# A change to a kernel

A Trainium2 kernel in raw Bass. Each change is traced through the code before it is run; then its result is given, and at the end why.

## The inputs

From the reference program:

~~~python
kernel_name = 'mk_audio_tower_d2_tok_audfeat512_r4_019aff'
~~~

The reference program's inputs, by name, type and shape:

~~~text
x: float32 [32, 500, 64]
L0_tok_weight: float32 [128, 192]
L0_tok_bias: float32 [1, 128]
L0_attn_theta_log: float32 [256]
L0_attn_nu_log: float32 [256]
L0_attn_gamma_log: float32 [256]
L0_attn_B_re: float32 [256, 128]
L0_attn_B_im: float32 [256, 128]
L0_attn_C_re: float32 [128, 256]
L0_attn_C_im: float32 [128, 256]
L0_attn_D: float32 [128, 128]
L0_ffn_gate_weight: float32 [16, 128]
L0_ffn_w1: float32 [16, 512, 128]
L0_ffn_w2: float32 [16, 128, 512]
L1_attn_Wq: float32 [128, 128]
L1_attn_Wk: float32 [128, 128]
L1_attn_Wv: float32 [128, 128]
L1_attn_Wo: float32 [128, 128]
L1_attn_idx_sample: int32 [38]
L1_ffn_w1: float32 [64, 128, 256]
L1_ffn_b1: float32 [64, 256]
L1_ffn_w2: float32 [64, 256, 128]
L1_ffn_b2: float32 [64, 128]
L1_ffn_router_w: float32 [128, 64]
L1_ffn_router_b: float32 [64]
~~~

## The kernel

This version passes the check below. Parts that the changes do not touch are left out, as marked.

~~~python
from contextlib import ExitStack
import concourse.bass as bass
from concourse import mybir
ALU = mybir.AluOpType
ACT = mybir.ActivationFunctionType
X = mybir.AxisListType.X
F32 = mybir.dt.float32
F16 = mybir.dt.float16
BF16 = mybir.dt.bfloat16
I32 = mybir.dt.int32
U32 = mybir.dt.uint32
B, L, D = 32, 166, 128
T = B * L
HALF = L // 2
NT = 2 * B
CH = 2 * L
NC = T // CH
# ... lines 18 to 24 left out
HC = FF1 // 128
NH, DH = 8, 16
NS = 38
NU = 25
HG = 4
GE, NG = 16, 4
# ... lines 31 to 33 left out
WB = 896
# ... lines 35 to 39 left out
SENT = -2.0e38
MARK = -3.0e38
CUT = -2.5e38
# ... lines 43 to 60 left out
STEP = 4
# ... lines 62 to 66 left out
class RecurrenceTables:
    def __init__(self, nc, k, ctx):
        def sb(name, shape, dt=F32):
            return ctx.enter_context(nc.sbuf_tensor(f"lru_{name}", shape, dt))
        self.nc, self.k = nc, k
        self.par = sb("par", [128, 3, 2])
        self.w_b = sb("w_b", [128, 2, HID])
        self.w_cr = sb("w_cr", [128, 2, 2, 128])
        self.w_d = sb("w_d", [128, 128])
        self.ex = sb("ex", [128, 7, 4])
        self.bits = sb("bits", [128, 4], I32)
        self.mag = sb("mag", [128, 4])
        self.ph = sb("ph", [128, 5, 2])
        self.time = sb("time", [128, TIMES])
        self.ang = sb("ang", [128, 4, 2, TIMES])
        self.powers = sb("powers", [128, 2, STEP])
        self.gamma = sb("gamma", [128, 2])
        self.factor = sb("factor", [128, 3, 2, STEP + 1])
        self.work = sb("work", [128, 2, STEP, 128])
        self.w_out = sb("w_out", [128, STEP + 1, 2, 2, 128])
        self.b_turned = sb("b_turned", [128, 2, 3, 128])
        self.on_diag = sb("on_diag", [128, 2, 2, STEP, 128])
        self.w_in = sb("w_in", [128, 2, 2, STEP, 128])
        self.lags = sb("lags", [128, STEP, 128])
        self.decay = sb("decay", [128, 2, GC])
        self.par_in = k.semaphore("lru_par_in")
        self.weights_in = k.semaphore("lru_weights_in")
        self.time_made = k.semaphore("lru_time_made")
        self.step = k.semaphore("lru_table_step")
        self.sine = k.semaphore("lru_sine")
        self.b_product = k.semaphore("lru_b_product")
        self.factors_made = k.semaphore("lru_factors_made")
        self.diag_made = k.semaphore("lru_diagonals_made")
        self.gammas = k.semaphore("lru_gammas_made")
        self.out_made = k.semaphore("lru_out_tables_made")
        self.done = k.semaphore("lru_tables_ready")
# ... lines 103 to 109 left out
    def pool_time(self):
        g = self.nc.gpsimd
        g.iota(self.time[:, 0:LC], [[STEP, LC]], base=STEP, channel_multiplier=0,
               allow_small_or_imprecise_dtypes=True).then_inc(self.time_made, 1)
        g.iota(self.time[:, LC:], [[1, STEP - 1]], base=1, channel_multiplier=0,
               allow_small_or_imprecise_dtypes=True).then_inc(self.time_made, 1)
    def pool_diagonals(self, pool, ident):
        pool.wait_ge(self.factors_made, 1)
        shape = [128, 2 * STEP, 128]
        for m in range(2):
            factor = self.factor[:, m, :, 0:STEP]
            for p in range(2):
                self.nc.gpsimd.tensor_tensor(self.on_diag[:, m, p], ident.unsqueeze(1).broadcast_to([128, STEP, 128]),
                                             factor[:, p].unsqueeze(2).broadcast_to([128, STEP, 128]), ALU.mult).then_inc(self.diag_made, 1)
# ... lines 124 to 130 left out
    def act_turned_inputs(self, act):
        act.wait_ge(self.gammas, 1)
        act.wait_ge(self.b_product, 1)
        for p in range(2):
            turned = self.k.bank[:, 7, 2 * p * 128:(2 * p + 2) * 128]
            self.nc.scalar.activation(self.b_turned[:, p, 0:2].rearrange("p q d -> p (q d)"), turned, ACT.Copy,
                                      scale=self.par[:, 2, p:p + 1]).then_inc(self.done, 1)
            self.nc.scalar.activation(self.b_turned[:, p, 2], turned[:, 128:], ACT.Copy, scale=self.gamma[:, p:p + 1]).then_inc(self.done, 1)
# ... lines 139 to 142 left out
    def dve_tables(self, dve, made, count):
# ... lines 144 to 147 left out
        def step(ins):
            n[0] += 1
            ins.then_inc(self.step, 1)
            dve.wait_ge(self.step, n[0])
# ... lines 152 to 173 left out
        both = par[:, 0:2, :].rearrange("p a b -> p (a b)")
# ... lines 175 to 196 left out
        dve.wait_ge(made, count)
# ... lines 198 to 207 left out
    def dve_out_tables(self, dve):
        v, work, w_out, w_cr, factor = self.nc.vector, self.work, self.w_out, self.w_cr, self.factor
        n = [0]
        for p in range(2):
# ... lines 212 to 215 left out
            for q, (x, y) in enumerate(((f_re, f_im), (f_neg, f_re))):
# ... lines 217 to 219 left out
                v.tensor_tensor(work[:, 1], c_im, y, ALU.mult).then_inc(self.out_made, 1)
                dve.wait_ge(self.out_made, n[0] + 1)
                v.tensor_tensor(w_out[:, 1:, p, q], work[:, 0], work[:, 1], ALU.subtract).then_inc(self.out_made, 1)
                n[0] += 2
def constants_and_tokens(nc, k, x, w_tok, bias, tables):
    with ExitStack() as ctx:
# ... lines 226 to 234 left out
        blank = k.semaphore("const_blank")
        made = k.semaphore("const_made")
# ... lines 237 to 239 left out
        def _(sp):
# ... lines 241 to 243 left out
            for p in range(parts):
                cols = slice(p * per * CH, (p + 1) * per * CH)
                sp.dma_start(xs[:, :, cols], x[:, :, cols]).then_inc(x_in[p], 16)
# ... lines 247 to 249 left out
        def _(pool):
            g = nc.gpsimd
            tables.pool_time()
            g.memset(k.ident[:], 0.0).then_inc(blank, 1)
# ... lines 254 to 257 left out
            g.memset(k.ones[:], 1.0).then_inc(made, 1)
# ... lines 259 to 261 left out
            g.affine_select(out=k.ident[:], in_=k.ident[:], compare_op=ALU.not_equal, fill=1.0, base=0,
                            pattern=[[-1, 128]], channel_multiplier=1).then_inc(made, 1)
            g.affine_select(out=k.sel[:], in_=k.sel[:], compare_op=ALU.not_equal, fill=1.0 / SCL, base=0,
                            pattern=[[-1, E0 + 1], [0, 128]], channel_multiplier=1).then_inc(blank, 1)
            g.affine_select(out=k.hm[:], in_=k.hm[:], compare_op=ALU.is_ge, fill=0.0, base=0,
                            pattern=[[-DH, NH]], channel_multiplier=1).then_inc(blank, 1)
            pool.wait_ge(blank, 5)
            g.affine_select(out=k.sel[:], in_=k.sel[:], compare_op=ALU.not_equal, fill=1.0 / SCL, base=-E1,
                            pattern=[[-1, E0 + 1], [0, 128]], channel_multiplier=1).then_inc(made, 1)
            g.affine_select(out=k.hm[:], in_=k.hm[:], compare_op=ALU.is_ge, fill=0.0, base=DH - 1,
                            pattern=[[DH, NH]], channel_multiplier=-1).then_inc(made, 1)
# ... lines 273 to 304 left out
def norm_statistics(nc, k, name, table, pieces=None, width=CH, tile=HALF, count=NC):
    tiles = count * (width // tile)
    with ExitStack() as ctx:
# ... lines 308 to 314 left out
        step = k.semaphore(f"{name}_step")
# ... lines 316 to 326 left out
        def chunks(eng, work, ahead=1):
            looped = (count // DEEP - ahead) * DEEP
            with eng.Fori(0, looped // DEEP) as i:
                for j in range(DEEP):
                    work(DEEP * i + j, j)
            for c in range(looped, count):
                work(c, c % DEEP)
        @block.tensor
        def _(pe):
# ... lines 336 to 339 left out
            def work(c, j):
                if not isinstance(c, int) or c + AHEAD < count:
                    means(c + AHEAD, (j + AHEAD) % DEEP)
                pe.wait_ge(squared, c + 1)
                for q in range(width // tile):
                    last = nc.tensor.matmul(k.bank[0:tile, DEEP, bass.ds(c * (width // tile) + q, 1)],
                                            sq[:, j, q * tile:(q + 1) * tile], k.mean_w[:, 0:1], start=True, stop=True)
                last.then_inc(var, 1)
# ... lines 348 to 351 left out
        def _(dve):
# ... lines 353 to 358 left out
            dve.wait_ge(var, count + DEEP)
# ... lines 360 to 380 left out
def recurrence(nc, k, tables):
    a = k.a
    with ExitStack() as ctx:
        def sb(name, shape, dt=F32):
            return ctx.enter_context(nc.sbuf_tensor(f"lru_{name}", shape, dt))
        def sem(name):
            return k.semaphore(f"lru_{name}")
# ... lines 388 to 413 left out
        turned = sem("ends_turned")
# ... lines 415 to 428 left out
        def _(sp):
            sp.wait_ge(zeros_made, 1)
            sp.dma_start(k.slots.rearrange("(p n) d -> p n d", p=128),
                         zeros[:].unsqueeze(1).broadcast_to([128, NST * ST // 128, 2 * 128])).then_inc(k.zeroed, 16)
# ... lines 433 to 452 left out
        def _(act):
# ... lines 454 to 457 left out
            def widen(n):
                j, cols = n % 2, slice(n * piece, (n + 1) * piece)
                act.wait_ge(raw_in[j], 16 * (n // 2 + 1))
                sc.activation(w0_first[:, cols], wst[:, j, :], ACT.Copy).then_inc(w_high, 1)
# ... lines 462 to 469 left out
        def _(dve):
# ... lines 471 to 476 left out
            def normed(c):
# ... lines 478 to 487 left out
                v.tensor_tensor(out[:, :, LC - 1, 0:L - whole], x[:, :, whole:], r[:, :, whole:], ALU.mult).then_inc(u_ready, 1)
            def state_part(g, p):
# ... lines 490 to 494 left out
                v.tensor_tensor(by_step(va[:]), pair, tab(cos, p), ALU.mult).then_inc(turned, 1)
                v.tensor_tensor(by_step(vb[:]), pair, tab(sin, p), ALU.mult).then_inc(turned, 1)
                dve.wait_ge(turned, 2 * m + 2)
# ... lines 498 to 522 left out
            def split(n):
                cols = slice(n * piece, (n + 1) * piece)
# ... lines 525 to 558 left out
        def _(pe):
# ... lines 560 to 579 left out
            def step_ends(g):
                pe.wait_ge(u_ready, PERG * (g + 1))
                for p in range(2):
                    if g:
                        pe.wait_ge(turned, 2 * (2 * (g - 1) + p) + 2)
# ... lines 585 to 630 left out
class Normed:
    def __init__(self, nc, k, ctx, name, width=CH, tile=HALF):
        self.nc, self.k = nc, k
        self.width, self.tile, self.tiles = width, tile, width // tile
        self.diag = ctx.enter_context(nc.sbuf_tensor(f"{name}_diag", [128, 2, self.tiles, tile], F32))
        self.ut = ctx.enter_context(nc.sbuf_tensor(f"{name}_ut", [128, 2, width], F32))
        self.diag_ready = k.semaphore(f"{name}_diag_ready")
        self.spread = k.semaphore(f"{name}_rstd_spread")
        self.u_ready = k.semaphore(f"{name}_u_ready")
    def pool_diagonal(self, pool, c, j):
        k, shape = self.k, [128, self.tiles, self.tile]
        pool.wait_ge(self.spread, c + 1)
        self.nc.gpsimd.tensor_tensor(
            self.diag[:, j], k.ident[:, 0:self.tile].unsqueeze(1).broadcast_to(shape),
            k.rstd[:, bass.ts(c, self.tiles)].unsqueeze(2).broadcast_to(shape), ALU.mult).then_inc(self.diag_ready, 1)
# ... lines 646 to 655 left out
def first_mixture(nc, k):
    a = k.a
    with ExitStack() as ctx:
        def sb(name, shape, dt=F32):
            return ctx.enter_context(nc.sbuf_tensor(f"m0_{name}", shape, dt))
        def sem(name):
            return k.semaphore(f"m0_{name}")
# ... lines 663 to 677 left out
        before = sb("before", [128, 128], F16)
# ... lines 679 to 700 left out
        made = sem("made")
# ... lines 702 to 707 left out
        counted = sem("counted")
# ... lines 709 to 712 left out
        turned = sem("weights_turned")
# ... lines 714 to 745 left out
        def _(pool):
# ... lines 747 to 751 left out
            g.iota(line[:], [[1, NST]], base=0, channel_multiplier=0, allow_small_or_imprecise_dtypes=True).then_inc(made, 1)
            g.iota(eline[:], [[1, E0]], base=0, channel_multiplier=0, allow_small_or_imprecise_dtypes=True).then_inc(made, 1)
            pool.wait_ge(made, 6)
            g.memset(going[:, :, 0:1], 0.0).then_inc(made, 1)
            g.affine_select(out=before[:], in_=before[:], compare_op=ALU.is_ge, fill=0.0, base=-1,
                            pattern=[[1, 128]], channel_multiplier=-1).then_inc(made, 1)
# ... lines 758 to 766 left out
        def _(act):
            sc = nc.scalar
            sc.activation(gi[:, 0:128], k.ident[:], ACT.Copy).then_inc(gate_in, 1)
# ... lines 770 to 779 left out
            for c in range(NCW):
                act.wait_ge(turned, c + 1)
# ... lines 782 to 787 left out
        def _(dve):
            v = nc.vector
            n = [0]
            def link(ins):
                n[0] += 1
                ins.then_inc(s, 1)
                dve.wait_ge(s, n[0])
# ... lines 795 to 821 left out
            v.memset(mask[T - (NTW - 1) * TW:, :, NTW - 1:], 0.0).then_inc(counted, 1)
            dve.wait_ge(counted, 1)
# ... lines 824 to 831 left out
            count, whole, ends, start = few[:, 0], few[:, 1], few[:, 2], few[:, 3]
# ... lines 833 to 873 left out
        def _(pe):
# ... lines 875 to 884 left out
            pe.wait_ge(counted, 1)
# ... lines 886 to 891 left out
            for c in range(NCW):
# ... lines 893 to 896 left out
                last.then_inc(turned, 1)
            pe.wait_ge(rt_ready, NCW)
            pe.wait_ge(owners, 1)
            pe.wait_ge(k.w0_split, NC)
# ... lines 901 to 918 left out
                                    start=(x == 0 and f == 0), stop=(x == E0 - 1 and f == FC - 1))
            last.then_inc(y_ready, 1)
            pe.wait_ge(y_kept, 1)
            for c in range(NCW):
# ... lines 923 to 928 stand in the diff
        def sb(name, shape, dt=F32):
            return ctx.enter_context(nc.sbuf_tensor(f"at_{name}", shape, dt))
        def sem(name):
            return k.semaphore(f"at_{name}")
        GR = HG * NU
        q_all = k.weights[0:HALF, 1].bitcast(F32).rearrange("p a b -> p (a b)").rearrange("p (n d) -> p n d", n=NT)
        kt_all = k.hc
        v_all = sb("v_all", [HALF, NT, 128])
# ... lines 937 to 944 stand in the diff
        step = sem("choose_step")
        step_pe = sem("choose_product")
        with ExitStack() as first:
            def sb1(name, shape, dt=F32):
                return first.enter_context(nc.sbuf_tensor(f"at_{name}", shape, dt))
            norm = Normed(nc, k, first, "at")
            ut = norm.ut
            w_qk = sb1("w_qk", [128, 3, 128])
            qt = sb1("qt", [128, 2, CH])
            kx = sb1("kx", [HALF, 2, 4, 128])
            idx = sb1("idx", [HALF, NS], I32)
            pos = sb1("pos", [HALF, 3, NS])
            line = sb1("line", [HALF, 2])
            pick = sb1("pick", [HALF, 2, NS + 1])
            ksm = sb1("ksm", [128, 2, NH, NS + 1])
# ... lines 960 to 969 stand in the diff
            kt_copied = sem("kt_copied")
            tok_ready = sem("token_major_ready")
            kx_copied = sem("k_copied")
# ... lines 973 to 978 left out
            block = first.enter_context(nc.Block())
            def exists(c):
                return not isinstance(c, int) or 0 <= c < NC
            def chunks(eng, work):
                for c in range(2):
                    work(c, c)
                with eng.Fori(1, NC // 2 - 1) as i:
                    for j in range(2):
# ... lines 987 to 992 stand in the diff
            def _(sp):
                for q, name in enumerate(("wq", "wv", "wk")):
                    sp.dma_start(w_qk[:, q], a[name]).then_inc(small_in, 16)
                sp.dma_start(w_o[:], a["wo"]).then_inc(small_in, 16)
                sp.dma_start(idx[:], a["idx"].partition_broadcast(HALF)).then_inc(small_in, 16)
                k.expert_weights.sync_pieces(sp, *PIECES_SAMPLE)
            @block.gpsimd
            def _(pool):
                g = nc.gpsimd
                g.iota(line[:], [[HALF, 2]], base=0, channel_multiplier=1,
                       allow_small_or_imprecise_dtypes=True).then_inc(made, 1)
                first, end = PIECES_SAMPLE
                for c in range(NC):
# ... lines 1006 to 1013 stand in the diff
                                pattern=[[-1, 128], [0, NU]], channel_multiplier=1).then_inc(made, 1)
            @block.scalar
            def _(act):
                def work(c, j):
                    act.wait_ge(qt_ready, c + 1)
                    if exists(c - 2):
                        act.wait_ge(sc_ready, 4 * (c - 1))
                    nc.scalar.activation(qt[:, j], k.bank[:, 2, 0:CH], ACT.Copy).then_inc(q_copied, 1)
                    act.wait_ge(kt_ready, c + 1)
                    nc.scalar.activation(kt_all[:, chunk(c)], k.bank[:, 3, 0:CH], ACT.Copy).then_inc(kt_copied, 1)
                    if exists(c - 2):
                        act.wait_ge(ks_ready, 2 * (c - 1))
                    for q in range(4):
                        act.wait_ge(tok_ready, 4 * c + q + 1)
                        for m, dst in enumerate((q_all[:, bass.ds(4 * c + q, 1), :].rearrange("p a b -> p (a b)"),
                                                 v_all[:, bass.ds(4 * c + q, 1), :].rearrange("p a b -> p (a b)"),
                                                 kx[:, j, q])):
                            last = nc.scalar.activation(dst, k.bank[0:HALF, 4 + q % 2, m * 128:(m + 1) * 128], ACT.Copy)
                        last.then_inc(kx_copied, 1)
                chunks(act, work)
                act.wait_ge(step_pe, 1)
                nc.scalar.activation(v_mean[:], k.bank[:, 2, 0:B], ACT.Copy, scale=1.0 / L)
            @block.vector
            def _(dve):
                v = nc.vector
                n = [0]
                def link(ins):
                    n[0] += 1
                    ins.then_inc(step, 1)
                    dve.wait_ge(step, n[0])
                norm.dve_start(dve)
                def normed(c, j):
# ... lines 1046 to 1050 left out
                    v.tensor_reduce(u_sum[:, bass.ts(c, 2)], ut[:, j].rearrange("p (b l) -> p b l", b=2), X,
                                    ALU.add).then_inc(u_summed, 1)
                def work(c, j):
                    for b in range(2):
                        dve.wait_ge(ks_ready, 2 * c + 2)
                        if exists(c - 1):
# ... lines 1057 to 1062 stand in the diff
                            normed(c + 2, j)
                        sc = score_bank(j, q).rearrange("p (h s) -> p h s", h=NH)
                        dve.wait_ge(sc_ready, m + 1)
                        v.tensor_reduce(peak[:, q % 2], sc[:, :, 0:NS], X, ALU.max).then_inc(peaked, 1)
# ... lines 1067 to 1072 stand in the diff
                dve.wait_ge(made, 1)
                link(v.tensor_copy(pos[:, 0], idx[:]))
                link(v.tensor_scalar(pos[:, 1], pos[:, 0], 0.0, float(L), ALU.is_lt, ALU.mult))
                link(v.tensor_tensor(pos[:, 2], pos[:, 0], pos[:, 1], ALU.add))
                link(v.tensor_scalar(pos[:, 0], pos[:, 2], 0.0, float(L - 1), ALU.max, ALU.min))
                for q in range(2):
                    link(v.tensor_scalar(pick[:, q, 0:NS], pos[:, 0], line[:, q:q + 1], None, ALU.is_equal))
# ... lines 1080 to 1116 stand in the diff
                def query(c, j):
                    pe.wait_ge(norm.u_ready, c + 1)
                    if exists(c - 1):
                        pe.wait_ge(q_copied, c)
                    t.matmul(k.bank[:, 2, 0:CH], w_qk[:, 0], ut[:, j], start=True, stop=True).then_inc(qt_ready, 1)
                def key(c, j):
                    if exists(c - 1):
                        pe.wait_ge(kt_copied, c)
                    t.matmul(k.bank[:, 3, 0:CH], w_qk[:, 2], ut[:, j], start=True, stop=True).then_inc(kt_ready, 1)
                def token_major(c, j, q):
                    if q >= 2 or exists(c - 1):
                        pe.wait_ge(kx_copied, 4 * c + q - 1)
                    t.matmul(k.bank[0:HALF, 4 + q % 2, 0:384], ut[:, j, q * HALF:(q + 1) * HALF],
                             w_qk[:].rearrange("p a b -> p (a b)"), start=True, stop=True).then_inc(tok_ready, 1)
                def samples(c, j, b):
# ... lines 1132 to 1134 left out
                    for half in range(2):
                        last = t.matmul(k.bank[:, 6, b * 64:b * 64 + NS + 1], kx[:, j, 2 * b + half], pick[:, half],
                                        start=(half == 0), stop=(half == 1))
                    last.then_inc(ks_ready, 1)
                def sampled_scores(c, j, q):
                    pe.wait_ge(ks_masked, 2 * c + q // 2 + 1)
                    pe.wait_ge(q_copied, c + 1)
                    if q >= 2 or q and exists(c - 1):
                        pe.wait_ge(measured, 4 * c + q - 1)
                    t.matmul(score_bank(j, q), qt[:, j, q * HALF:(q + 1) * HALF],
                             ksm[:, q // 2].rearrange("p a b -> p (a b)"), start=True, stop=True).then_inc(sc_ready, 1)
# ... lines 1146 to 1151 stand in the diff
                        key(c + 1, 1 - j)
                    if exists(c + 2):
                        if exists(c - 1):
                            pe.wait_ge(measured, 4 * c - 1)
                        norm.pe_spread(pe, c + 2, j)
                    for q in range(4):
                        if ahead:
                            token_major(c + 1, 1 - j, q)
                        sampled_scores(c, j, q)
                for j in range(2):
                    norm.pe_spread(pe, j, j)
                pe.wait_ge(small_in, 80)
                query(0, 0)
# ... lines 1165 to 1188 stand in the diff
        def sem(name):
# ... lines 1190 to 1198 stand in the diff
        qm = sb("qm", [128, 2, NR])
        nmax = sb("nmax", [GR, 2, 2])
        prob = sb("prob", [GR, 2, 2, L])
        tot = sb("tot", [GR, 2, 2, 2])
# ... lines 1203 to 1209 stand in the diff
        staged = sem("q_staged")
        gathered = sem("q_gathered")
        qmask = sem("q_masked")
        scored = sem("scored")
# ... lines 1214 to 1217 left out
        turned = sem("prob_turned")
# ... lines 1219 to 1225 left out
        block = ctx.enter_context(nc.Block())
        def batches(eng, step):
            for x in range(U):
                step(x, x)
            with eng.Fori(1, B // U) as i:
                for x in range(U):
                    step(U * i + x, x)
        def exists(b):
            return not isinstance(b, int) or 0 <= b < B
        @block.sync
        def _(sp):
# ... lines 1237 to 1254 stand in the diff
            s = nc.scalar
            def exponentials(b, x):
                if not exists(b):
                    return
                act.wait_ge(maxed, b + 1)
                if exists(b - 2):
                    act.wait_ge(turned, b - 1)
                for g in range(2):
                    s.activation(prob[:, x % 2, g], k.bank[0:GR, 2, g * L:(g + 1) * L], ACT.Exp, bias=nmax[:, x % 2, g:g + 1],
                                 accum_out=tot[:, x % 2, 0, g:g + 1]).then_inc(expd, 1)
            def turned_copy(b, x):
                if not exists(b):
                    return
                act.wait_ge(turned, b + 1)
                if exists(b - 2):
                    act.wait_ge(pv_ready, b - 1)
                s.activation(pt[:, x % 2].rearrange("p a b -> p (a b)"), k.bank[0:HALF, 3, 0:4 * GR], ACT.Copy).then_inc(pt_ready, 1)
            def output_copy(b, x):
# ... lines 1273 to 1277 left out
                s.activation(ot[:, x % 2], k.bank[:, 5, 0:L], ACT.Identity, bias=v_mean[:, bass.ds(b, 1)]).then_inc(ot_ready, 1)
            def step(b, x):
                if exists(b):
                    if exists(b - 2):
                        act.wait_ge(gathered, b - 1)
                    s.activation(qs[:, x % 2], q_all[:, bass.ts(b, 2), :], ACT.Copy).then_inc(staged, 1)
                exponentials(b - 1, x - 1)
                turned_copy(b - 1, x - 1)
                output_copy(b - 2, x - 2)
            batches(act, step)
            exponentials(B - 1, B - 1)
            turned_copy(B - 1, B - 1)
            output_copy(B - 2, B - 2)
            output_copy(B - 1, B - 1)
# ... lines 1292 to 1298 stand in the diff
            v.tensor_reduce(urow[:, 4:5], urow[:, 0:4], X, ALU.add).then_inc(prep, 1)
            dve.wait_ge(prep, 4)
            v.tensor_scalar(urow[:, 0:1], urow[:, 4:5], 1.0, None, ALU.add).then_inc(prep, 1)
            dve.wait_ge(prep, 5)
            def one_hots(b, x):
# ... lines 1304 to 1306 left out
                if exists(b - U):
                    dve.wait_ge(scat, b - U + 1)
                v.tensor_scalar(oht[:, x % U], k.bank[0:GR, 0, 0:2 * L].rearrange("p (g l) -> p g l", g=2), urow[0:GR, 0:1], None,
# ... lines 1310 to 1312 left out
                for half in range(2):
                    v.tensor_tensor(oh[:, x % 2, half].rearrange("p (h u) -> p h u", h=NH),
                                    rank_t[:, half, bass.ts(b, NH)].unsqueeze(2).broadcast_to([HALF, NH, NU]),
                                    uline[:].unsqueeze(1).broadcast_to([HALF, NH, NU]), ALU.is_equal).then_inc(onehot, 1)
            def head_mask(b, x):
# ... lines 1318 to 1322 left out
                v.tensor_tensor(qm[:, x % 2].rearrange("p (h u) -> p h u", h=NH), k.bank[:, 1, 0:NR].rearrange("p (h u) -> p h u", h=NH),
                                hmu[:].unsqueeze(2).broadcast_to([128, NH, NU]), ALU.mult).then_inc(qmask, 1)
# ... lines 1325 to 1332 left out
            def normalise(b, x):
# ... lines 1334 to 1338 left out
                for g in range(2):
                    v.tensor_scalar(prob[:, x % 2, g], prob[:, x % 2, g], tot[:, x % 2, 1, g:g + 1], -1.0 / L, ALU.mult,
                                    ALU.add).then_inc(normed, 1)
            def value_mask(b, x):
# ... lines 1343 to 1347 left out
                v.tensor_tensor(pv[:, x % 2], k.bank[0:GR, 4, 0:256].rearrange("p (g d) -> p g d", g=2),
                                hmt[:].rearrange("p g h d -> p g (h d)"), ALU.mult).then_inc(pv_masked, 1)
            def residual(b, x):
# ... lines 1351 to 1353 left out
                v.tensor_tensor(k.h[:, bass.ts(b, L)], k.h[:, bass.ts(b, L)], k.bank[:, 7, 0:L], ALU.add).then_inc(added, 1)
            def step(b, x):
                one_hots(b, x)
                maxima(b - 1, x - 1)
                value_mask(b - 2, x - 2)
# ... lines 1359 to 1371 stand in the diff
                for g in range(2):
                    last = t.matmul(k.bank[0:GR, 0, g * L:(g + 1) * L], expand[:, bass.ds(at, 1), g].rearrange("p a b -> p (a b)"),
                                    rank[:, gb], start=True, stop=True)
                last.then_inc(rows, 1)
            def gather(b, x):
# ... lines 1377 to 1380 left out
                for half in range(2):
                    last = t.matmul(k.bank[:, 1, 0:NR], qs[:, x % 2, half], oh[:, x % 2, half], start=(half == 0), stop=(half == 1))
                last.then_inc(gathered, 1)
            def score(b, x):
# ... lines 1385 to 1389 left out
                for g in range(2):
                    last = t.matmul(k.bank[0:GR, 2, g * L:(g + 1) * L], qm[:, x % 2, g * GR:(g + 1) * GR],
                                    kt_all[:, bass.ts(b, L)], start=True, stop=True)
                last.then_inc(scored, 1)
            def turn(b, x):
# ... lines 1395 to 1404 left out
                last.then_inc(turned, 1)
# ... lines 1406 to 1426 left out
            def project(b, x):
# ... lines 1428 to 1432 left out
                t.matmul(k.bank[:, 7, 0:L], w_o[:], ot[:, x % 2], start=True, stop=True).then_inc(proj, 1)
            def step(b, x, following):
                score(b - 1, x - 1)
                values(b - 2, x - 2)
                gather(b, x)
                project(b - 3, x - 3)
                if following:
                    rank_rows(b + 1, *following)
                turn(b - 1, x - 1)
                scatter(b - 2, x - 2)
            half_b = B // 2
            passes = half_b // U
            def one_pass(i, half, last=False):
                for x in range(U):
                    following = (half, U * i + (x + 1 - half * half_b))
                    if last and x == U - 1:
                        following = (1, 0) if half == 0 else None
                    step(U * i + x, x, following)
            rank_rows(0, 0, 0)
# ... lines 1452 to 1457 stand in the diff
            one_pass(2 * passes - 1, 1, last=True)
            for b in range(B, B + 3):
                score(b - 1, b - 1)
# ... lines 1461 to 1464 left out
PIECES = 4
PIECE = GE * HC * 128 // PIECES
GROUP = 2 * PIECES
PIECES_N3, PIECES_SAMPLE, PIECES_ATTEND, PIECES_N4 = (0, 5), (5, 19), (19, 29), (29, NG * GROUP)
class ExpertWeights:
    def __init__(self, nc, k, ctx):
        def sb(name, shape, dt=F32):
            return ctx.enter_context(nc.sbuf_tensor(f"ew_{name}", shape, dt))
        self.nc, self.k = nc, k
        self.raw = sb("raw", [128, 2, PIECE])
        self.left = sb("left", [128, PIECE])
        self.made = sb("made", [128, 2, 2, PIECE], F16)
        self.raw_in = [k.semaphore(f"ew_raw_in{p}") for p in range(2)]
        self.rounded = k.semaphore("ew_rounded")
        self.raw_read = k.semaphore("ew_raw_read")
        self.widened = k.semaphore("ew_widened")
        self.split = k.semaphore("ew_split")
    def place(self, n):
        mat, cols = n % GROUP // PIECES, slice(n % PIECES * PIECE, (n % PIECES + 1) * PIECE)
# ... lines 1484 to 1492 left out
    def sync_keep(self, sp, n):
        if n < GROUP:
            return
        mat, cols = n % GROUP // PIECES, slice(n % PIECES * PIECE, (n % PIECES + 1) * PIECE)
        sp.wait_ge(self.split, n + 1)
        sp.dma_start(self.k.kept[n // GROUP - 1, :, 2 * mat:2 * mat + 2, cols], self.made[:, n % 2]).then_inc(self.k.kept_out[n % 2], 16)
# ... lines 1499 to 1523 left out
def second_mixture(nc, k, out):
    a = k.a
    with ExitStack() as ctx:
        def sb(name, shape, dt=F32):
            return ctx.enter_context(nc.sbuf_tensor(f"m1_{name}", shape, dt))
        def sem(name):
            return k.semaphore(f"m1_{name}")
        drop = E1 - TOP1
        HW = WB // 2
        PT = 2 * CW // TW
# ... lines 1534 to 1547 left out
        work = sb("work", [128, PT, E1 + 8])
# ... lines 1549 to 1551 left out
        best = sb("best", [128, PT, 8])
# ... lines 1553 to 1570 left out
        turned = sem("comb_turned")
# ... lines 1572 to 1597 left out
        def _(sp):
# ... lines 1599 to 1601 left out
            def weights(grp):
                if grp >= 2:
                    sp.wait_ge(y_ready[1], (grp - 1) * NWB * GE + KEEP)
                for m in range(4):
                    sp.dma_start(k.weights[:, grp % 2, m], k.kept[grp - 1, :, m]).then_inc(group_in, 16)
            def store(tb):
                cols = slice(tb * WB, min((tb + 1) * WB, T))
                sp.wait_ge(h_added, tb + 1)
                sp.dma_start(out[:, cols], k.h[:, cols]).then_inc(stored, 16)
# ... lines 1611 to 1616 left out
        def _(pool):
            g = nc.gpsimd
            g.memset(row[:, :, :, E1:E1 + 8], SENT).then_inc(filled, 1)
# ... lines 1620 to 1648 left out
        def _(act):
# ... lines 1650 to 1656 left out
            def comb_copies(p):
                act.wait_ge(turned, p + 1)
# ... lines 1659 to 1702 left out
        def _(dve):
            v = nc.vector
            n = [0]
            def link(ins):
                n[0] += 1
                ins.then_inc(s, 1)
                dve.wait_ge(s, n[0])
# ... lines 1710 to 1793 left out
        def _(pe):
# ... lines 1795 to 1803 left out
            def turn(p):
# ... lines 1805 to 1809 left out
                last.then_inc(turned, 1)
# ... lines 1811 to 1906 left out
def audio_tower(nc, a, out):
    k = Kernel()
    k.a = a
    with ExitStack() as ctx:
        def sb(name, shape, dt=F32):
            return ctx.enter_context(nc.sbuf_tensor(name, shape, dt))
        early = []
        def semaphore(name):
            early.append(nc.alloc_semaphore(name=name))
            return early[-1]
        k.semaphore = lambda name: ctx.enter_context(nc.semaphore(name))
        k.bank = ctx.enter_context(nc.psum_tensor("bank", [128, 8, 512], F32))
# ... lines 1919 to 1921 left out
        k.ident = sb("ident", [128, 128])
        k.mean_w = sb("mean_w", [128, 128])
        k.ones = sb("ones", [128, 128])
# ... lines 1925 to 1932 left out
        k.kept = nc.dram_tensor("expert_factors", (NG - 1, 128, 4, GE * HC * 128), F16, kind="Internal").ap()
# ... lines 1934 to 1991 left out
~~~

## The check

Each version is built for the chip and then run in the instruction-level simulator with its race detector on. The run must end, and the outputs must be finite and agree with the reference within bounds. A version can fail by a data race, a semaphore race, a deadlock, NaN or inf, wrong values, a read of memory that it has not written, or a refusal by the build. The simulator fills memory that was never written with NaN and refuses most reads of bytes that still belong to an earlier tile.

## Change 1, to the kernel above

~~~diff
--- before.py
+++ after.py
@@ -923,6 +923,64 @@
                 if c >= 4:
                     pe.wait_ge(added, c - 3)
                 t.matmul(k.bank[:, c % 4, 0:CW], ym[:], rt[:, span(c)], start=True, stop=True).then_inc(out, 1)
+class Choice:
+    def __init__(self, nc, k, ctx):
+        def sb(name, shape, dt=F32):
+            return ctx.enter_context(nc.sbuf_tensor(f"ch_{name}", shape, dt))
+        self.nc, self.k = nc, k
+        self.cand = sb("cand", [128, L + 8])
+        self.best = sb("best", [128, 8])
+        self.chosen = sb("chosen", [128, L])
+        self.count = sb("count", [128, L])
+        self.rank = sb("rank", [128, 2, L], BF16)
+        self.rank_t = sb("rank_t", [HALF, 2, 2 * 128])
+        self.measures = k.semaphore("ch_measures_turned")
+        self.step = k.semaphore("ch_step")
+        self.counted = k.semaphore("ch_counted")
+        self.turned = k.semaphore("ch_counts_turned")
+        self.kept = k.semaphore("ch_counts_kept")
+        self.n = 0
+    def link(self, dve, ins):
+        self.n += 1
+        ins.then_inc(self.step, 1)
+        dve.wait_ge(self.step, self.n)
+    def pe_measures(self, pe, g, m_all, cols):
+        for q in range(2):
+            last = self.nc.tensor.transpose(self.k.bank[:, 6, cols + q * HALF:cols + (q + 1) * HALF],
+                                            m_all[:, q, g * 128:(g + 1) * 128], self.k.ident[0:HALF, 0:HALF])
+        last.then_inc(self.measures, 1)
+    def dve_take(self, dve, g, cols):
+        v = self.nc.vector
+        dve.wait_ge(self.measures, g + 1)
+        v.memset(self.cand[:, L:], SENT).then_inc(self.step, 1)
+        self.n += 1
+        self.link(dve, v.tensor_copy(self.cand[:, 0:L], self.k.bank[:, 6, cols:cols + L]))
+    def dve_round(self, dve, last_round=False):
+        v = self.nc.vector
+        self.link(dve, v.max(self.best[:], self.cand[:]))
+        if last_round:
+            self.link(dve, v.memset(self.best[:, NU % 8:8], SENT))
+        self.link(dve, v.match_replace(self.cand[:], self.best[:], self.cand[:], MARK))
+    def dve_number(self, dve, g):
+        v = self.nc.vector
+        if g:
+            dve.wait_ge(self.turned, g)
+        self.link(dve, v.tensor_scalar(self.chosen[:], self.cand[:, 0:L], CUT, None, ALU.is_le))
+        self.link(dve, v.tensor_tensor_scan(self.count[:], self.k.ones[:, 0:1].broadcast_to([128, L]), self.chosen[:], 0.0,
+                                            ALU.mult, ALU.add))
+        v.tensor_tensor(self.count[:], self.count[:], self.chosen[:], ALU.mult).then_inc(self.counted, 1)
+        dve.wait_ge(self.counted, g + 1)
+        v.tensor_copy(self.rank[:, g], self.count[:]).then_inc(self.kept, 1)
+    def pe_counts(self, pe, g, cols):
+        pe.wait_ge(self.counted, g + 1)
+        for half in range(2):
+            last = self.nc.tensor.transpose(self.k.bank[0:HALF, 6, cols + half * 128:cols + (half + 1) * 128],
+                                            self.count[:, half * HALF:(half + 1) * HALF], self.k.ident[:])
+        last.then_inc(self.turned, 1)
+    def dve_keep(self, dve, g, cols):
+        dve.wait_ge(self.turned, g + 1)
+        self.nc.vector.tensor_copy(self.rank_t[:, :, g * 128:(g + 1) * 128],
+                                   self.k.bank[0:HALF, 6, cols:cols + 256].rearrange("p (a b) -> p a b", a=2)).then_inc(self.kept, 1)
 def sparse_attention(nc, k):
     a = k.a
     with ExitStack() as ctx:
@@ -937,8 +995,10 @@
         w_o = sb("w_o", [128, 128])
         v_mean = sb("v_mean", [128, B])
         hmu = sb("hmu", [128, NH])
-        rank_t = sb("rank_t", [HALF, 2, 2 * 128])
-        rank = sb("rank", [128, 2, L], BF16)
+        choice = Choice(nc, k, ctx)
+        uline = sb("uline", [HALF, NU])
+        urow = sb("urow", [128, 5])
+        hmt = sb("hmt", [GR, 2, NH, DH])
         expand = sb("expand", [128, 16, 2, GR], BF16)
         small_in = sem("small_in")
         made = sem("made")
@@ -960,10 +1020,6 @@
             peak = sb1("peak", [HALF, 2, NH])
             m_all = sb1("m_all", [HALF, 2, 2 * 128])
             u_sum = sb1("u_sum", [128, B])
-            cand = sb1("cand", [128, 2, L + 8])
-            best = sb1("best", [128, 2, 8])
-            chosen = sb1("chosen", [128, 2, L])
-            count = sb1("count", [128, 2, L])
             qt_ready = sem("qt_ready")
             q_copied = sem("q_copied")
             kt_ready = sem("kt_ready")
@@ -987,6 +1043,8 @@
                         work(2 * i + j, j)
                 for c in range(NC - 2, NC):
                     work(c, c % 2)
+            SPLIT, CHOICE_COLS = NC // 2, 128
+            TAKE, COUNT = SPLIT + 1, NC - 2
             def score_bank(j, q):
                 return k.bank[0:HALF, 7 if q % 2 else 1 - j, 0:NH * (NS + 1)]
             @block.sync
@@ -1006,8 +1064,19 @@
                     norm.pool_diagonal(pool, c, c % 2)
                     if 1 <= c <= end - first:
                         k.expert_weights.pool_pieces(pool, first + c - 1, first + c)
+                g.iota(uline[:], [[1, NU]], base=1, channel_multiplier=0, allow_small_or_imprecise_dtypes=True)
+                g.iota(urow[:, 0:1], [[0, 1]], base=0, channel_multiplier=1,
+                       allow_small_or_imprecise_dtypes=True).then_inc(made, 1)
+                g.memset(hmt[:], 1.0).then_inc(made, 1)
                 g.memset(expand[:], 0.0).then_inc(made, 1)
-                pool.wait_ge(made, 2)
+                pool.wait_ge(made, 4)
+                for q in range(2):
+                    g.affine_select(out=hmt[:, q], in_=hmt[:, q], compare_op=ALU.is_ge, fill=0.0, base=NU * HG * q,
+                                    pattern=[[-NU, NH], [0, DH]], channel_multiplier=1).then_inc(made, 1)
+                pool.wait_ge(made, 6)
+                for q in range(2):
+                    g.affine_select(out=hmt[:, q], in_=hmt[:, q], compare_op=ALU.is_ge, fill=0.0, base=NU - 1 - NU * HG * q,
+                                    pattern=[[NU, NH], [0, DH]], channel_multiplier=-1)
                 g.affine_select(out=expand[:].rearrange("p b g (h u) -> p (b g h) u", h=HG),
                                 in_=expand[:].rearrange("p b g (h u) -> p (b g h) u", h=HG),
                                 compare_op=ALU.not_equal, fill=1.0, base=0,
@@ -1057,6 +1126,10 @@
                             dve.wait_ge(sc_ready, 4 * c)
                         v.tensor_tensor(ksm[:, b], k.bank[:, 6, b * 64:b * 64 + NS + 1].unsqueeze(1).broadcast_to([128, NH, NS + 1]),
                                         k.hm[:].unsqueeze(2).broadcast_to([128, NH, NS + 1]), ALU.mult).then_inc(ks_masked, 1)
+                    if isinstance(c, int) and c == TAKE:
+                        choice.dve_take(dve, 0, CHOICE_COLS)
+                    if isinstance(c, int) and c == COUNT:
+                        choice.dve_keep(dve, 0, CHOICE_COLS)
                     for q in range(4):
                         m = 4 * c + q
                         if q == 3 and exists(c + 2):
@@ -1067,6 +1140,10 @@
                         dve.wait_ge(peaked, m + 1)
                         v.tensor_tensor(m_all[:, q % 2, bass.ds((2 * c + q // 2) * NH, NH)], peak[:, q % 2],
                                         sc[:, :, NS:NS + 1].rearrange("p a b -> p (a b)"), ALU.subtract).then_inc(measured, 1)
+                        if isinstance(c, int) and TAKE <= c <= TAKE + NU // 8 and q == 1:
+                            choice.dve_round(dve, c - TAKE == NU // 8)
+                        if isinstance(c, int) and c == COUNT - 1 and q == 3:
+                            choice.dve_number(dve, 0)
                 normed(0, 0)
                 normed(1, 1)
                 dve.wait_ge(small_in, 80)
@@ -1080,37 +1157,13 @@
                 link(v.tensor_reduce(pos[:, 1, 0:2], pick[:, :, 0:NS], X, ALU.add))
                 link(v.tensor_scalar(pick[:, :, NS:NS + 1], pos[:, 1, 0:2].unsqueeze(2), 1.0 / NS, None, ALU.mult))
                 link(v.tensor_scalar(hmu[:], k.hm[:], DH ** -0.5, None, ALU.mult))
-                link(v.memset(cand[:], SENT))
-                chunks(dve, work)
-                dve.wait_ge(step_pe, 1)
-                for gq in range(4):
-                    last = v.tensor_copy(cand[:, gq // 2, (gq % 2) * HALF:(gq % 2) * HALF + HALF],
-                                         k.bank[:, 0, gq * HALF:(gq + 1) * HALF])
-                link(last)
-                for r in range(NU // 8):
-                    for g in range(2):
-                        last = v.max(best[:, g], cand[:, g])
-                    link(last)
-                    for g in range(2):
-                        last = v.match_replace(cand[:, g], best[:, g], cand[:, g], MARK)
-                    link(last)
-                for g in range(2):
-                    last = v.max(best[:, g], cand[:, g])
-                link(last)
-                link(v.memset(best[:, :, NU % 8:8], SENT))
-                for g in range(2):
-                    last = v.match_replace(cand[:, g], best[:, g], cand[:, g], MARK)
-                link(last)
-                link(v.tensor_scalar(chosen[:], cand[:, :, 0:L], CUT, None, ALU.is_le))
-                for g in range(2):
-                    last = v.tensor_tensor_scan(count[:, g], k.ones[:, 0:1].broadcast_to([128, L]), chosen[:, g], 0.0, ALU.mult, ALU.add)
-                link(last)
-                link(v.tensor_tensor(count[:], count[:], chosen[:], ALU.mult))
-                v.tensor_copy(rank[:], count[:]).then_inc(step, 1)
-                dve.wait_ge(step_pe, 2)
-                for gq in range(4):
-                    g, half = gq // 2, gq % 2
-                    v.tensor_copy(rank_t[:, half, g * 128:(g + 1) * 128], k.bank[0:HALF, 1, gq * 128:(gq + 1) * 128])
+                for c in range(2):
+                    work(c, c)
+                with dve.Fori(1, SPLIT // 2) as i:
+                    for j in range(2):
+                        work(2 * i + j, j)
+                for c in range(SPLIT, NC):
+                    work(c, c % 2)
             @block.tensor
             def _(pe):
                 t = nc.tensor
@@ -1146,6 +1199,14 @@
                 def work(c, j):
                     ahead = exists(c + 1)
                     samples(c, j, 0)
+                    if isinstance(c, int) and c == TAKE:
+                        choice.pe_measures(pe, 0, m_all, CHOICE_COLS)
+                    if isinstance(c, int) and c == TAKE + 1:
+                        pe.wait_ge(choice.step, 2)
+                    if isinstance(c, int) and c == COUNT:
+                        choice.pe_counts(pe, 0, CHOICE_COLS)
+                    if isinstance(c, int) and c == COUNT + 1:
+                        pe.wait_ge(choice.kept, 2)
                     samples(c, j, 1)
                     if ahead:
                         query(c + 1, 1 - j)
@@ -1165,24 +1226,21 @@
                 key(0, 0)
                 for q in range(4):
                     token_major(0, 0, q)
-                pe.wait_ge(step, 10)
-                chunks(pe, work)
+                pe.wait_ge(step, 9)
+                for c in range(2):
+                    work(c, c)
+                with pe.Fori(1, SPLIT // 2) as i:
+                    for j in range(2):
+                        work(2 * i + j, j)
+                for c in range(SPLIT, NC):
+                    work(c, c % 2)
                 pe.wait_ge(u_summed, NC)
                 pe.wait_ge(q_copied, NC)
-                t.matmul(k.bank[:, 2, 0:B], w_qk[:, 1], u_sum[:], start=True, stop=True)
+                t.matmul(k.bank[:, 2, 0:B], w_qk[:, 1], u_sum[:], start=True, stop=True).then_inc(step_pe, 1)
                 pe.wait_ge(measured, NT)
-                for gq in range(4):
-                    last = t.transpose(k.bank[:, 0, gq * HALF:(gq + 1) * HALF],
-                                       m_all[:, gq % 2, (gq // 2) * 128:(gq // 2 + 1) * 128], k.ident[0:HALF, 0:HALF])
-                last.then_inc(step_pe, 1)
-                pe.wait_ge(step, 10 + 1 + 2 * (NU // 8) + 6)
-                for gq in range(4):
-                    g, half = gq // 2, gq % 2
-                    last = t.transpose(k.bank[0:HALF, 1, gq * 128:(gq + 1) * 128], count[:, g, half * HALF:(half + 1) * HALF],
-                                       k.ident[:])
-                last.then_inc(step_pe, 1)
-        attend(nc, k, q_all, kt_all, v_all, v_mean, w_o, hmu, rank, rank_t, expand)
-def attend(nc, k, q_all, kt_all, v_all, v_mean, w_o, hmu, rank, rank_t, expand):
+                choice.pe_measures(pe, 1, m_all, 0)
+        attend(nc, k, q_all, kt_all, v_all, v_mean, w_o, hmu, choice, expand, uline, urow, hmt)
+def attend(nc, k, q_all, kt_all, v_all, v_mean, w_o, hmu, choice, expand, uline, urow, hmt):
     with ExitStack() as ctx:
         def sb(name, shape, dt=F32):
             return ctx.enter_context(nc.sbuf_tensor(f"att_{name}", shape, dt))
@@ -1190,9 +1248,8 @@
             return k.semaphore(f"att_{name}")
         NR, GR = NH * NU, HG * NU
         U = 4
-        uline = sb("uline", [HALF, NU])
-        urow = sb("urow", [128, 5])
-        hmt = sb("hmt", [GR, 2, NH, DH])
+        COUNT_AT = B // 2 - U
+        rank, rank_t = choice.rank, choice.rank_t
         oht = sb("oht", [GR, U, 2, L])
         oh = sb("oh", [HALF, 2, 2, NR])
         qs = sb("qs", [HALF, 2, 2, 128])
@@ -1203,7 +1260,6 @@
         pt = sb("pt", [HALF, 2, 4, GR])
         pv = sb("pv", [GR, 2, 2, 128])
         ot = sb("ot", [128, 2, L])
-        made = sem("made")
         prep = sem("prep")
         rows = sem("rank_rows")
         onehot = sem("onehot")
@@ -1237,18 +1293,6 @@
             k.expert_weights.sync_pieces(sp, *PIECES_ATTEND)
         @block.gpsimd
         def _(pool):
-            g = nc.gpsimd
-            g.iota(uline[:], [[1, NU]], base=1, channel_multiplier=0, allow_small_or_imprecise_dtypes=True).then_inc(made, 1)
-            g.iota(urow[:, 0:1], [[0, 1]], base=0, channel_multiplier=1, allow_small_or_imprecise_dtypes=True).then_inc(made, 1)
-            g.memset(hmt[:], 1.0).then_inc(made, 1)
-            pool.wait_ge(made, 3)
-            for q in range(2):
-                g.affine_select(out=hmt[:, q], in_=hmt[:, q], compare_op=ALU.is_ge, fill=0.0, base=NU * HG * q,
-                                pattern=[[-NU, NH], [0, DH]], channel_multiplier=1).then_inc(made, 1)
-            pool.wait_ge(made, 5)
-            for q in range(2):
-                g.affine_select(out=hmt[:, q], in_=hmt[:, q], compare_op=ALU.is_ge, fill=0.0, base=NU - 1 - NU * HG * q,
-                                pattern=[[NU, NH], [0, DH]], channel_multiplier=-1).then_inc(made, 1)
             k.expert_weights.pool_pieces(pool, *PIECES_ATTEND)
         @block.scalar
         def _(act):
@@ -1292,7 +1336,6 @@
         @block.vector
         def _(dve):
             v = nc.vector
-            dve.wait_ge(made, 7)
             for m, edge in enumerate((NU, 2 * NU, 3 * NU)):
                 v.tensor_scalar(urow[:, m + 1:m + 2], urow[:, 0:1], float(edge), -float(NU), ALU.is_ge, ALU.mult).then_inc(prep, 1)
             dve.wait_ge(prep, 3)
@@ -1359,13 +1402,23 @@
                 normalise(b - 1, x - 1)
                 head_mask(b, x)
                 residual(b - 3, x - 3)
-            batches(dve, step)
+            choice.dve_take(dve, 1, 0)
+            for b in range(B // 2):
+                step(b, b)
+                if b <= NU // 8:
+                    choice.dve_round(dve, b == NU // 8)
+                if b == NU // 8 + 1:
+                    choice.dve_number(dve, 1)
+                if b == COUNT_AT:
+                    choice.dve_keep(dve, 1, 0)
+            with dve.Fori(B // 2 // U, B // U) as i:
+                for x in range(U):
+                    step(U * i + x, x)
             for b in range(B, B + 3):
                 step(b, b)
         @block.tensor
         def _(pe):
             t = nc.tensor
-            pe.wait_ge(made, 7)
             def rank_rows(b, gb, at):
                 if exists(b - 1):
                     pe.wait_ge(onehot, 3 * b)
@@ -1452,6 +1505,8 @@
             one_pass(0, 0)
             with pe.Fori(1, passes - 1) as i:
                 one_pass(i, 0)
+            choice.pe_counts(pe, 1, 0)
+            pe.wait_ge(choice.kept, 3)
             one_pass(passes - 1, 0, last=True)
             with pe.Fori(passes, 2 * passes - 1) as i:
                 one_pass(i, 1)
~~~

### Trace

1. Hunks in order.
 - New class `Choice`: SBUF `cand`, `best`, `chosen`, `count` for one group, plus `rank` and `rank_t`; five semaphores; PSUM bank 6.
 - `sparse_attention`: `choice`, `uline`, `urow` and `hmt` now live in its ctx; the two-group buffers go.
 - `SPLIT`, `TAKE`, `COUNT` are added; Pool builds `uline`, `urow`, `hmt` here, with new `made` counts.
 - DVE and PE loops are split at chunk 8, with group 0 hooks. `pe.wait_ge(step, 10)` becomes 9. `step_pe` moves to the mean matmul.
 - `attend`: its Pool setup and `made` waits go; DVE runs steps 0..15 unrolled; PE gets `pe_counts(pe, 1, 0)` and a `kept` wait.

2. Constants: T = 5312, CH = 332, NC = 16, so SPLIT = 8, TAKE = 9, COUNT = 14. NU // 8 = 3. DVE and PE run chunks 0 and 1, then Fori(1, 4) gives 2..7, then 8..15. Parity `c % 2` matches `j`, and each hook tests `isinstance(c, int)`. All chunks are covered once.

3. Is `step` really 9 at the PE wait? The links are copy, scalar, add, clamp (4), two `is_equal` (6), `tensor_reduce` (7), `pick` mean (8), `hmu` (9). The deleted `cand` memset was the tenth. The new number is exact, and `pick` is written by count 8.

4. Pool `made`: `line` 1, `urow` 2, `hmt` memset 3, `expand` memset 4, then `pool.wait_ge(made, 4)`. The first `hmt` selects give 5 and 6, and `pool.wait_ge(made, 6)` guards the second in-place pair. The `expand` select follows its memset through the wait at 4. DVE's `wait_ge(made, 1)` can be met first only by `line`, the earliest increment on that FIFO queue.

5. The removed `made` 7 waits in `attend` protected `uline`, `urow` and `hmt`. Who orders them now? The writes lie in the first block and the reads in the second. The same crossing already carries `expand` (Pool to PE) and `v_mean` (an ACT copy without increment). The block boundary is the ordering; its code is not printed.

6. Are group 0 measures complete at TAKE? `m_all` columns 0:128 come from `(2c + q//2) * NH < 128`, that is c ≤ 7, which is 32 `measured` increments. PE in `work(8)`, q = 3, waits for `measured` 4*8+3-1 = 34. It then enters `work(9)` and `pe_measures`. Later chunks write columns from 128 up. Ordered and disjoint.

7. Bank 6 at chunk 9: samples use columns 0:39 and 64:103, the transposes 128:294. The transposes sit between two closed accumulation groups, so clearing the bank's written bits spoils no sum. Could DVE be reading the bank? Its chunk 8 mask reads ended before `sampled_scores(8, ., 3)` passed `ks_masked` 18. Its chunk 9 reads wait for `ks_ready` 20, after `samples(9, ., 1)`, hence after the transposes. No overlap.

8. `dve_take` reads bank 6 after that, yet `pe.wait_ge(choice.step, 2)` comes after `samples(10, ., 0)` has already written the bank. Is that a collision? Before reaching it PE passed `sampled_scores(9, ., 3)`, waiting for `measured` 38. DVE reaches 37 only after the take's `link` wait. The late wait is harmless.

9. Rounds run at chunks 9, 10, 11, 12 after q = 1. Three replace 8 each; the fourth blanks `best[:, 1:8]` and replaces 1, total 25. Each instruction is linked. The SENT pad is written before the copy's link. `dve_number` runs at chunk 13, q = 3; `counted` reaches 1 and `kept` 1.

10. PE at chunk 14: `pe_counts` waits `counted` 1, whose producer needs only `sc_ready` 56 from `work(13)`. No cycle. It writes columns 128:384 on 83 partitions, inside the bank. DVE at 14 waits `ks_ready` 30 and `turned` 1, then copies. The next bank 6 write is `samples(15, ., 0)`, behind `measured` 58. That increment follows the keep on VectorE, a strict FIFO queue; the old code likewise put one increment on the last of several DVE instructions. The keep has therefore read the bank.

11. `step_pe`: ACT waits 1 and reads bank 2, and the increment is now on the matmul that writes it. That matmul waits `q_copied` 16 and `u_summed` 16. No user of the old value 2 remains.

12. `pe_measures(pe, 1, m_all, 0)` follows `measured` 64, so all mask reads and the group 0 keep are over. It reads columns 128:256. In `attend`, `dve_take(1)` waits `measures` 2; `choice.n` continues in step with its semaphore, which stays allocated.

13. `attend` DVE: `step(b, b)` for 0..15, then Fori(4, 8) for 16..31. The printed uses of x are modulo 2 or U, so x = b agrees with the other engines. Rounds come at b = 0..3, number at 4. `dve_number` waits `turned` 1 before overwriting `count`; it is already met.

14. PE has `passes` = 4: steps 0..11, then `pe_counts` waits `counted` 2 (DVE b = 4), then `kept` 3. Can 3 be met by something else? The order is rank0, keep0, rank1, keep1, and keep1 needs `turned` 2. So 3 means rank[:, 1] is written. `rank_rows(16)` reads it only at the end of the last first-half pass. DVE steps 5..11 need nothing from `pe_counts`: no deadlock.

15. `dve_keep(1)` comes after step 12, and `one_hots(16)` reads `rank_t` columns from 128. DVE has no wait on `kept` 4. Is this a same-engine stale read? Between them, `onehot` increments of b = 13 come after the keep in FIFO order, PE gathers behind them, and DVE's `head_mask` consumes that gather before b = 16. Its wait line is left out, but it reads bank 1, which `gathered` signals.

16. Bank 6 in `attend`: printed uses are banks 0 to 5 and 7. The value and scatter bodies are left out; their readers name banks 4 and 5. Take, counts and keep on bank 6 are chained by `counted` and `turned`.

17. Operands: transposes are fp32 with `ident` slices of matching size, shapes as before. `rank` in BF16 holds at most 25, exact. GR is defined before `hmt`. SBUF: the choice scratch is 2056 B against 4112 B before in the first phase, where `hmt`, `uline`, `urow` add 1144 B; `attend` grows by 2056 B. Neither that total nor the semaphore total (four more) can be formed from printed lines.

18. No fault was followed to a failure. The riskiest new access is the bank 6 sharing between DVE's take or keep and the next chunk's samples, closed by `pe.wait_ge(measured, 4 * c + q - 1)`. The remaining risk lies in left-out lines and resource totals. The forecast is that the version should pass.

Verdict before the run: it passes the check (chance of passing: 83 in 100).

### Result

The version passed the check. It also gave the right result on a Trainium2 chip.

## Why change 1 passed

A near version failed with a data race:

~~~text
PsumBankConflict: PSUM bank conflict (core 0): PE WRITE(bank) and the earlier Activation READ(bank) both use PSUM bank 4, partitions 0-31, and nothing orders them: the earlier instruction is Activation instruction #391 and engine PE is only synchronized with Activation instructions through #388.
Prior Instruction I-7600 : ACT Activation out=[dt.float32@at_kx_set+768:[[1024, 83], [1, 128]]] in=[dt.float32@bank_set+2304:[[4096, 83], [1, 128]], 0, 1, 0] func=ActivationFunctionType.Copy  update:S[at_k_copied]++1
[cut]
~~~

From that version to this one:

~~~diff
--- before.py
+++ after.py
@@ -1141,5 +1141,5 @@
                         v.tensor_tensor(m_all[:, q % 2, bass.ds((2 * c + q // 2) * NH, NH)], peak[:, q % 2],
                                         sc[:, :, NS:NS + 1].rearrange("p a b -> p (a b)"), ALU.subtract).then_inc(measured, 1)
-                        if isinstance(c, int) and TAKE <= c < COUNT and q == 1:
+                        if isinstance(c, int) and TAKE <= c <= TAKE + NU // 8 and q == 1:
                             choice.dve_round(dve, c - TAKE == NU // 8)
                         if isinstance(c, int) and c == COUNT - 1 and q == 3:
@@ -1233,10 +1233,5 @@
                     for j in range(2):
                         work(2 * i + j, j)
-                for c in range(SPLIT, TAKE + 2):
-                    work(c, c % 2)
-                with pe.Fori((TAKE + 2) // 2, COUNT // 2) as i:
-                    for j in range(2):
-                        work(2 * i + j, 1 - j if TAKE % 2 == 0 else j)
-                for c in range(COUNT, NC):
+                for c in range(SPLIT, NC):
                     work(c, c % 2)
                 pe.wait_ge(u_summed, NC)
~~~

PE's chunk sequence is the place most easily broken: bank reuse is guarded by absolute counts such as `pe.wait_ge(kx_copied, 4 * c + q - 1)`, which protect only if each chunk runs once, in order. Here PE runs `for c in range(2)`, `pe.Fori(1, SPLIT // 2)` and `for c in range(SPLIT, NC)`: chunks 0-1, 2-7, 8-15.

The near version ran `range(SPLIT, TAKE + 2)`, chunks 8, 9, 10, then `pe.Fori((TAKE + 2) // 2, COUNT // 2)`. With TAKE 9 and COUNT 14 this is i = 5, 6, so chunks 10 to 13: chunk 10 ran twice. Its repeat issued `token_major(11, ...)` again with waits already met.

The message fits. The read of `bank_set+2304` is bank 4, column 256, and `at_kx_set+768` is slot 1, q = 2: an odd chunk, likely 11. ACT makes three copies per q, so #388 closes q = 1, which the first `token_major(11, 1, 3)` awaited at 46. The repeated q = 0 waits only for 43 and writes bank 4 while #391 is unordered. The chunk is inferred; the banks and engines are printed. The PSUM page's rule decides: two engines on one bank and quadrant must be ordered.

In the chunk loop the new transposes stay ordered in bank 6 by `ks_masked`, `ks_ready` and `measured`.

The trace in hindsight. The forecast was right. Step 2 decided the part the near version broke, by listing 0-1, 2-7, 8-15 with each chunk once. Steps 7, 8 and 10 closed the bank 6 sharing: recounted, `ks_masked` 18, `measured` 38 and 58, `ks_ready` 20 and 30 all hold. The `step` count 9, the 25 replacements, the `kept` order and the 2056 and 1144 byte sums also hold.

Steps 5, 15, 16 and 17 rested partly on left-out lines or unformed totals: the block boundary, the `head_mask` wait, bank 6 in the value and scatter bodies, and SBUF and semaphore totals. The pass settles these for the check; the separate chip run gave the right result but does not prove every ordering.

To carry over. When a chunk loop is split into unrolled and `Fori` parts to hang new work on certain chunks, list the chunk numbers each engine runs: waits on absolute counts stop protecting a PSUM bank once a chunk is repeated.
